# A change to a kernel

A Trainium2 kernel in Tile for eight cores. Each change is traced through the code before it is run; then its result is given, and at the end why.

## The inputs

From the reference program:

~~~python
kernel_name = 'mk_adj_preln_d4_adj_r2_740d5d'
~~~

The reference program's inputs, by name, type and shape, before any split over the cores:

~~~text
x: bfloat16 [1354, 256]
adj: bfloat16 [1354, 1354]
L0_gnn_W_node: bfloat16 [256, 256]
L0_gnn_b_node: bfloat16 [256]
L0_gnn_K: bfloat16 [4, 256, 256]
L0_gnn_A_self: bfloat16 [4, 256]
L0_gnn_A_neigh: bfloat16 [4, 256]
L1_gnn_Wq: bfloat16 [256, 256]
L1_gnn_bq: bfloat16 [256]
L1_gnn_Wk: bfloat16 [256, 256]
L1_gnn_bk: bfloat16 [256]
L1_gnn_Wv: bfloat16 [256, 256]
L1_gnn_bv: bfloat16 [256]
L2_gnn_t: bfloat16 [1]
L2_gnn_weight: bfloat16 [256, 256]
L3_gnn_W: bfloat16 [256, 256]
L3_gnn_b: bfloat16 [256]
~~~

## The kernel

This version passes the check below.

~~~python
import concourse.bass as bass
from concourse import mybir
from concourse.expressions import smin
from concourse.replica_groups import get_cc_xor_peer_info
N, D = 1354, 256
NT = 11
TB = 112
KL = 106
NC = 8
G = [list(range(NC))]
F32 = mybir.dt.float32
BF = mybir.dt.bfloat16
ALU = mybir.AluOpType
ACT = mybir.ActivationFunctionType
AX = mybir.AxisListType
ENG = mybir.EngineType
BIG = 1.0e10
PAD = -1.0e20
VW = 258
def input_shard_spec():
    return {}
def kt(t):
    return 128 if t < 8 else (KL if t == NT - 1 else TB)
def kernel(tc, ins, outs):
    nc = tc.nc
    out = outs[0]
    with tc.tile_pool(name="sb", bufs=1) as P, \
            tc.tile_pool(name="ps", bufs=1, space=bass.MemoryType.PSUM) as Q:
        _body(tc, nc, ins, out, P, Q)
def _body(tc, nc, ins, out, P, Q):
    V, S, T, GP = nc.vector, nc.scalar, nc.tensor, nc.gpsimd
    def st(shape, dt, name):
        return P.tile(shape, dt, name=name, tag=name)
    def bank(tag, bufs, name, shape=(128, 512), dt=F32):
        return Q.tile(list(shape), dt, name=name, tag=tag, bufs=bufs)
    def agg(name, shape=(128, 512), dt=F32):
        return bank("agg", 2, name, shape, dt)
    def wo(name, shape=(128, 512), dt=F32):
        return bank("wo", 1, name, shape, dt)
    def pb(name, shape=(128, 512), dt=F32):
        return bank("pb", 1, name, shape, dt)
    xA = st([128, D], BF, "xA")
    xB = st([42, D], BF, "xB")
    aA = st([128, 1360], BF, "aA")
    aB = st([42, 1360], BF, "aB")
    x, adj = ins["x"], ins["adj"]
    kk = st([128, 4, 2, D], BF, "kk")
    def wload(name, key, eng=nc.sync):
        t = st([128, 2, D], BF, name)
        eng.dma_start(out=t[:], in_=ins[key].rearrange("(c p) f -> p c f", p=128))
        return t
    def kload(eng, h):
        eng.dma_start(out=kk[:, h:h + 2].rearrange("p h c f -> p (h c) f"),
                      in_=ins["L0_gnn_K"][h:h + 2].rearrange("h (c p) f -> p (h c) f", p=128))
    kload(nc.sync, 0)
    wn = wload("wn", "L0_gnn_W_node", GP)
    pid_s = nc.sync.partition_id()
    pid_a = nc.scalar.partition_id()
    sB = pid_s * 42 + 1024
    sC = smin(pid_s * 42 + 1060, 1348)
    nc.scalar.dma_start(out=xA[:], in_=x[bass.ds(pid_a * 128, 128), :])
    nc.sync.dma_start(out=aA[:, 0:N], in_=adj[bass.ds(pid_s * 128, 128), :])
    S.preload_act_table_set("natural_log_exp_and_others")
    nc.sync.dma_start(out=xB[0:36, :], in_=x[bass.ds(sB, 36), :])
    nc.sync.dma_start(out=xB[36:42, :], in_=x[bass.ds(sC, 6), :])
    kload(nc.sync, 2)
    nc.sync.dma_start(out=aB[0:36, 0:N], in_=adj[bass.ds(sB, 36), :])
    nc.sync.dma_start(out=aB[36:42, 0:N], in_=adj[bass.ds(sC, 6), :])
    bnode = st([128, 2], BF, "bnode")
    nc.sync.dma_start(out=bnode[:], in_=ins["L0_gnn_b_node"].rearrange("(c p) -> p c", p=128))
    wall = st([128, 12, D], BF, "wall")
    late = st([128, 4], BF, "late")
    wq, wk, wv, w2, w3 = (wall[:, 2 * z:2 * z + 2] for z in range(5))
    bv_b, b3_b, bq, ts_b = wall[:, 10], wall[:, 11], late[:, 0:2], late[:, 2:3]
    eps5 = st([128, 1], F32, "eps5")
    V.memset(eps5[:], 1e-5)
    eps8 = st([128, 1], F32, "eps8")
    V.memset(eps8[:], 1e-8)
    ones = st([128, 512], BF, "ones")
    V.memset(ones[:], 1.0)
    V.memset(aA[:, N:], PAD)
    V.memset(aB[:, N:], PAD)
    tA = st([128, 3, 128], BF, "tA")
    tB = st([42, 3, 128], BF, "tB")
    V.memset(tA[:, :, TB:], PAD)
    V.memset(tB[:, :, TB:], PAD)
    pR2 = st([128, 3, 128], BF, "pR2")
    V.memset(pR2[:, :, TB:], 0.0)
    vA = st([128, VW], BF, "vA")
    vB = st([42, VW], BF, "vB")
    V.memset(vA[:, D:], 1.0)
    V.memset(vB[:, D:], 1.0)
    ident = st([128, 128], BF, "ident")
    GP.affine_select(out=ident[:], in_=ones[:, 0:128], pattern=[[-1, 128]], compare_op=ALU.is_equal,
                     fill=0.0, base=0, channel_multiplier=1)
    ident2 = st([128, 128], BF, "ident2")
    order = tc.manual_schedule(engines={ENG.PE, ENG.DVE, ENG.Activation})
    order.__enter__()
    def spin(name, n, cols=512):
        ps = agg(f"spin_{name}")
        for _ in range(n):
            T.matmul(ps[:, 0:cols], lhsT=ones[:, 0:128], rhs=ones[:, 0:cols], start=True, stop=True)
    class Norm:
        def __init__(self, k, n):
            self.k, self.n = k, n
            self.mv = st([n, 2], F32, f"mv{k}")
            self.s6 = st([n, 6], F32, f"s6{k}")
            self.lnv = st([n, 1], F32, f"lnv{k}")
            self.rs = st([n, 1], F32, f"rs{k}")
            self.tmp = st([n, D], BF, f"tmp{k}")
            self.h = st([n, D], BF, f"h{k}")
        def stats(self, src):
            self.stats_first(src)
            self.stats_last()
        def stats_first(self, src):
            self.src = src
            V.bn_stats(self.s6[:], src)
        def stats_last(self):
            V.bn_aggr(self.mv[:], self.s6[:])
        def rstd(self):
            S.activation(self.lnv[:], self.mv[:, 1:2], ACT.Ln, bias=eps5[0:self.n, :])
            S.activation(self.rs[:], self.lnv[:], ACT.Exp, scale=-0.5)
        def center(self):
            V.tensor_scalar(self.tmp[:], self.src, self.mv[:, 0:1], 0.0, ALU.subtract, ALU.max)
        def finish(self, scale=None, parts=1):
            w = D // parts
            for z in range(parts):
                V.tensor_scalar(self.h[:, z * w:(z + 1) * w], self.tmp[:, z * w:(z + 1) * w], self.rs[:, 0:1], scale,
                                ALU.mult, ALU.bypass if scale is None else ALU.mult)
    LA = [Norm(f"{k}A", 128) for k in range(4)]
    LB = [Norm(f"{k}B", 42) for k in range(4)]
    ROWS_A = "R p f -> S p R f"
    ROWS_B = "R (k p) f -> S (R p) k f"
    def gather(k, hA, hB):
        eA = [st([128, 8, 128], BF, f"eA{k}{c}") for c in range(2)]
        eB = st([128, 3, D], BF, f"eB{k}")
        with tc.collective(replica_groups=G, shared_outs=[eA[0][:], eA[1][:], eB[:]], sems=3) as cc:
            incs = [cc.remote_dma_broadcast_einops(eA[c][:], hA[:, c * 128:(c + 1) * 128], remote_sem=cc.sems[c],
                                                   repeat=ROWS_A) for c in range(2)]
            iB = cc.remote_dma_broadcast_einops(eB[0:TB], hB, remote_sem=cc.sems[2], repeat=ROWS_B, sizes={"k": 3})
            for c in range(2):
                cc.wait_inc(cc.sems[c], incs[c], acquire=[eA[c][:]])
            cc.wait_inc(cc.sems[2], iB, acquire=[eB[:]])
        return eA, eB
    def rows(e, t, c):
        return e[0][c][:, t, :] if t < 8 else e[1][0:kt(t), t - 8, c * 128:(c + 1) * 128]
    def agg_part(ps, e, w, c, lo, hi, t0, t1):
        for t in range(t0, t1):
            T.matmul(ps, lhsT=rows(e, t, c), rhs=w[0:kt(t), t, lo:hi], start=t == 0, stop=t == NT - 1)
    def aggregate_A(k, e, w, mid=None, between=None):
        g = st([128, 2, 128], BF, f"gA{k}")
        p0, p1 = agg(f"pa0{k}"), agg(f"pa1{k}")
        agg_part(p0[:, 0:128], e, w, 0, 0, 128, 0, 8)
        if between:
            between()
        agg_part(p1[:, 0:128], e, w, 1, 0, 128, 0, 8)
        if mid:
            mid()
        agg_part(p0[:, 0:128], e, w, 0, 0, 128, 8, NT)
        V.tensor_copy(g[:, 0, :], p0[:, 0:128])
        agg_part(p1[:, 0:128], e, w, 1, 0, 128, 8, NT)
        S.copy(g[:, 1, :], p1[:, 0:128])
        return g
    def aggregate_B(k, e, w):
        ps = pb(f"pagB{k}")
        agg_part(ps[:, 0:42], e, w, 0, 128, 170, 0, NT)
        agg_part(ps[:, 64:106], e, w, 1, 128, 170, 0, NT)
        return ps
    def evac_B(k, ps):
        g = st([128, 2, 42], BF, f"gB{k}")
        S.copy(g[:], ps[:, 0:128].rearrange("p (c i) -> p c i", c=2)[:, :, 0:42])
        return g
    def project(ps, g, w, start=True, stop=True):
        for c in range(2):
            T.matmul(ps, lhsT=g[:, c, :], rhs=w[:, c, :], start=start and c == 0, stop=stop and c == 1)
    def transpose_w(w, name, tile_fn, copy):
        ps = tile_fn(f"pst_{name}", (128, 2, 2, 128), BF)
        for a in range(2):
            for c in range(2):
                T.transpose(ps[:, c, a, :], w[:, a, c * 128:(c + 1) * 128], ident[:])
        t = st([128, 2, D], BF, name)
        copy(t[:].rearrange("p c f -> p (c f)"), ps[:].rearrange("p c a f -> p (c a f)"))
        return t
    def krq(a):
        return a.rearrange("p (r k q) -> p k r q", r=8, k=3)
    def as_krq(t):
        return t[:, :, 0:TB].rearrange("p k (r q) -> p k r q", r=8)
    def cols(main, tail, t):
        return main[:, t * 128:(t + 1) * 128] if t < 8 else tail[:, t - 8, :]
    def load_T(ps, main, tail, n, w, t0, t1, idn, stop):
        base = t0 // 4 * 4 if n == 128 else 0
        last = min(base + 4, NT) if n == 128 else NT
        for t in range(t0, t1):
            T.matmul(ps[:, (t - base) * w:(t - base + 1) * w], lhsT=cols(main, tail, t), rhs=idn[0:n, 0:w],
                     start=t == base, stop=stop and t == last - 1, skip_group_check=True)
    SPAN = [(0, 4), (4, 8), (8, NT)]
    def ti(ap, n, i):
        return ap[:, 0:n * i].rearrange("p (t i) -> p t i", i=i)
    def add_diag(ps, dg, n, w, cnt):
        T.matmul(ps[:, 0:cnt * w], lhsT=ones[0:n, 0:128], rhs=dg[:].unsqueeze(1).to_broadcast([n, cnt, w]),
                 start=False, stop=True, skip_group_check=True)
    class Tree:
        def __init__(self, a, n):
            self.a, self.n = a, n
            self.f = [st([n, w], BF, f"f{w}_{n}") for w in (677, 339, 170)]
            self.nm = st([n, 1], F32, f"nm0{n}")
            self.dg = st([n, n], BF, f"dg0{n}")
        def step(self, k, eng=None):
            a, f, eng = self.a, self.f, eng or V
            if k == 0:
                eng.tensor_tensor(f[0][:], a[:, 0:677], a[:, 677:1354], ALU.max)
            elif k == 1:
                eng.tensor_tensor(f[1][:], f[0][:, 0:339], f[0][:, 338:677], ALU.max)
            elif k == 2:
                eng.tensor_tensor(f[2][:], f[1][:, 0:170], f[1][:, 169:339], ALU.max)
            elif k == 3:
                V.tensor_reduce(self.nm[:], f[2][:], axis=AX.X, op=ALU.max, negate=True)
            else:
                V.tensor_scalar(self.dg[:], ident[0:self.n, 0:self.n], self.nm[:, 0:1], None, ALU.mult)
    trA, trB = Tree(aA, 128), Tree(aB, 42)
    kbar = st([128, 2, D], BF, "kbar")
    psk = pb("psk")
    def ksum(h):
        T.matmul(psk[:], lhsT=ident[:], rhs=kk[:, h].rearrange("p c f -> p (c f)"), start=h == 0, stop=h == 3)
    spin("head", 6)
    V.tensor_tensor(ident2[:], ident[:], ident[:], ALU.add)
    LA[0].stats(xA[:])
    LA[0].rstd()
    LA[0].center()
    ksum(0)
    ksum(1)
    p0T = st([128, NT, 170], BF, "p0T")
    b0 = [bank("big", 3, f"p0A{b}") for b in range(3)]
    S.copy(as_krq(tA), krq(aA[:, 1024:1360]))
    trA.step(0)
    LA[0].finish()
    trA.step(1)
    for b, (t0, t1) in enumerate(SPAN):
        load_T(b0[b], aA, tA, 128, 128, t0, t1, ident, False)
    aT = st([128, NT, 170], BF, "aT")
    def evac_T(ps, b):
        t0, t1 = SPAN[b]
        S.copy(aT[:, t0:t1, 0:128], ti(ps, t1 - t0, 128))
    evac_T(b0[0], 0)
    wnT = transpose_w(wn, "wnT", wo, S.copy)
    LB[0].stats_first(xB[:])
    trA.step(2)
    LB[0].stats_last()
    trA.step(3)
    LB[0].rstd()
    ksum(2)
    ksum(3)
    b0B = bank("bigB", 1, "p0B")
    load_T(b0B, aB, tB, 42, 42, 0, 8, ident, False)
    trA.step(4)
    LB[0].center()
    LB[0].finish()
    V.memset(wall[0:1, :, 0:1], 0.0)
    V.memset(late[0:1, :], 0.0)
    S.activation(kbar[:].rearrange("p c f -> p (c f)"), psk[:], ACT.Copy, scale=0.25)
    for b, (t0, t1) in enumerate(SPAN):
        add_diag(b0[b], trA.dg, 128, 128, t1 - t0)
        S.activation(p0T[:, t0:t1, 0:128], ti(b0[b], t1 - t0, 128), ACT.Exp, scale=BIG)
    wc = st([128, 2, D], BF, "wc")
    ps = wo("pswc", (128, 2, D))
    for dch in range(2):
        for e in range(2):
            T.matmul(ps[:, dch, :], lhsT=wnT[:, e, dch * 128:(dch + 1) * 128], rhs=kbar[:, e, :],
                     start=e == 0, stop=e == 1)
    S.copy(wc[:].rearrange("p c f -> p (c f)"), ps[:].rearrange("p c f -> p (c f)"))
    e0 = gather(0, LA[0].h, LB[0].h[:])
    for w, key in ((wq, "L1_gnn_Wq"), (wk, "L1_gnn_Wk")):
        nc.sync.dma_start(out=w, in_=ins[key].rearrange("(c p) f -> p c f", p=128))
    nc.sync.dma_start(out=bq, in_=ins["L1_gnn_bq"].rearrange("(c p) -> p c", p=128))
    nc.sync.dma_start(out=wv, in_=ins["L1_gnn_Wv"].rearrange("(c p) f -> p c f", p=128))
    nc.sync.dma_start(out=bv_b, in_=ins["L1_gnn_bv"][:].partition_broadcast(128))
    nc.sync.dma_start(out=w2, in_=ins["L2_gnn_weight"].rearrange("(c p) f -> p c f", p=128))
    nc.sync.dma_start(out=ts_b, in_=ins["L2_gnn_t"][:].partition_broadcast(128))
    nc.sync.dma_start(out=w3, in_=ins["L3_gnn_W"].rearrange("(c p) f -> p c f", p=128))
    nc.sync.dma_start(out=b3_b, in_=ins["L3_gnn_b"][:].partition_broadcast(128))
    V.tensor_copy(as_krq(tB), krq(aB[:, 1024:1360]))
    for k in range(5):
        trB.step(k)
    def rowsum(ps, w, lo, hi):
        for t in range(NT):
            T.matmul(ps, lhsT=w[0:kt(t), t, lo:hi], rhs=ones[0:kt(t), 0:1], start=t == 0, stop=t == NT - 1)
    bc_b = st([128, D], F32, "bc_b")
    gA = st([128, 2, 128], BF, "gA0")
    p0, p1 = agg("pa00"), agg("pa10")
    pgB = bank("big", 3, "pagB0")
    psbc = pb("psbc")
    for b, (t0, t1) in enumerate(SPAN):
        agg_part(p0[:, 0:128], e0, p0T, 0, 0, 128, t0, t1)
        if b == 2:
            V.tensor_copy(gA[:, 0, :], p0[:, 0:128])
        agg_part(p1[:, 0:128], e0, p0T, 1, 0, 128, t0, t1)
    for e in range(2):
        T.matmul(psbc[:, 0:D], lhsT=bnode[:, e:e + 1].to_broadcast([128, 128]), rhs=kbar[:, e, :],
                 start=e == 0, stop=e == 1)
    S.copy(gA[:, 1, :], p1[:, 0:128])
    S.copy(bc_b[:], psbc[:, 0:D])
    rowsum(pgB[:, 256:257], p0T, 0, 128)
    pA = wo("pA0")
    rcA = st([128, 1], F32, "rcA")
    V.reciprocal(rcA[:], pgB[:, 256:257])
    project(pA[:, 0:D], gA, wc)
    load_T(b0B, aB, tB, 42, 42, 8, NT, ident, False)
    add_diag(b0B, trB.dg, 42, 42, NT)
    S.activation(p0T[:, :, 128:170], ti(b0B, NT, 42), ACT.Exp, scale=BIG)
    t0A = st([128, D], F32, "t0A")
    x1A = st([128, D], F32, "x1A")
    V.scalar_tensor_tensor(t0A[:], pA[:, 0:D], rcA[:, 0:1], bc_b[:], ALU.mult, ALU.add)
    V.scalar_tensor_tensor(x1A[:], t0A[:], 0.0, xA[:], ALU.max, ALU.add)
    rcB = st([42, 1], F32, "rcB")
    t0B = st([42, D], F32, "t0B")
    x1B = st([42, D], F32, "x1B")
    LA[1].stats(x1A[:])
    mqk = st([128, 2, D], BF, "mqk")
    cqs = st([128, 2], F32, "cqs")
    psm = bank("big", 3, "psm", (128, 2, D))
    for dch in range(2):
        for e in range(2):
            T.matmul(psm[:, dch, :], lhsT=wq[:, e, dch * 128:(dch + 1) * 128], rhs=wk[:, e, :],
                     start=e == 0, stop=e == 1)
    psc = agg("psc")
    for dch in range(2):
        for e in range(2):
            T.matmul(psc[:, dch:dch + 1], lhsT=wk[:, e, dch * 128:(dch + 1) * 128], rhs=bq[:, e:e + 1],
                     start=e == 0, stop=e == 1)
    agg_part(pgB[:, 0:42], e0, p0T, 0, 128, 170, 0, NT)
    agg_part(pgB[:, 64:106], e0, p0T, 1, 128, 170, 0, NT)
    rowsum(pA[0:42, 256:257], p0T, 128, 170)
    gB = st([128, 2, 42], BF, "gB0")
    V.tensor_copy(gB[:], pgB[:, 0:128].rearrange("p (c i) -> p c i", c=2)[:, :, 0:42])
    LA[1].rstd()
    S.activation(cqs[:], psc[:, 0:2], ACT.Copy, scale=1.0 / 16.0)
    S.copy(mqk[:].rearrange("p c f -> p (c f)"), psm[:].rearrange("p c f -> p (c f)"))
    LA[1].center()
    V.reciprocal(rcB[:], pA[0:42, 256:257])
    LA[1].finish(parts=2)
    pB = pb("pB0")
    project(pB[0:42, 0:D], gB, wc)
    CH = [(0, 512), (512, 1024), (1024, 1360)]
    def transpose_h(k, h, n):
        hT = st([128, 2, n], BF, f"hT{k}{n}")
        ps = agg(f"pst{k}{n}", (128, 2, n), BF)
        for c in range(2):
            T.transpose(ps[:, c, :], h[:, c * 128:(c + 1) * 128], ident[0:n, 0:n])
        S.copy(hT[:], ps[:])
        return hT
    hTA = st([128, 2, 128], BF, "hT1128")
    psh = [agg(f"pst1128{c}", (128, 128), BF) for c in range(2)]
    for c in range(2):
        T.transpose(psh[c][:], LA[1].h[:, c * 128:(c + 1) * 128], ident[:])
        S.copy(hTA[:, c, :], psh[c][:])
    wvT = st([128, 2, D], BF, "wvT")
    pwv = bank("bigB", 1, "pst_wvT", (128, 2, 2, 128), BF)
    for a in range(2):
        for c in range(2):
            T.transpose(pwv[:, c, a, :], wv[:, a, c * 128:(c + 1) * 128], ident[:])
    S.copy(wvT[:].rearrange("p c f -> p (c f)"), pwv[:].rearrange("p c a f -> p (c a f)"))
    V.scalar_tensor_tensor(t0B[:], pB[0:42, 0:D], rcB[:, 0:1], bc_b[0:42, :], ALU.mult, ALU.add)
    V.scalar_tensor_tensor(x1B[:], t0B[:], 0.0, xB[:], ALU.max, ALU.add)
    psA = [bank("big", 3, f"psA{b}") for b in range(3)]
    def load_A(b):
        lo, hi = CH[b]
        T.matmul(psA[b][:, 0:hi - lo], lhsT=ident2[:], rhs=aA[:, lo:hi], start=True, stop=False, skip_group_check=True)
    load_A(0)
    qA = st([128, 2, 128], BF, "qA")
    qB = st([128, 2, 42], BF, "qB")
    def queries(hT, n, q, mid=None):
        pq = [agg(f"psq{n}{c}") for c in range(2)]
        for c in range(2):
            for e in range(2):
                T.matmul(pq[c][:, 0:n], lhsT=mqk[:, e, c * 128:(c + 1) * 128], rhs=hT[:, e, :],
                         start=e == 0, stop=e == 1)
        for c in range(2):
            S.activation(q[:, c, :], pq[c][:, 0:n], ACT.Identity, bias=cqs[:, c:c + 1], scale=1.0 / 16.0)
            if mid and c == 0:
                mid()
    LB[1].stats(x1B[:])
    queries(hTA, 128, qA, LB[1].rstd)
    load_A(1)
    load_A(2)
    psv = pb("psv")
    project(psv[:, 0:D], hTA, wvT)
    LB[1].center()
    LB[1].finish()
    eTA = [st([128, 8, 128], BF, f"eTA{c}") for c in range(2)]
    eTB = st([128, 8, 2, 42], BF, "eTB")
    eVA = st([128, 8, VW], BF, "eVA")
    eVB = st([128, 3, VW], BF, "eVB")
    flat = "p c f -> p (c f)"
    nm3 = st([128, 3], F32, "nm3")
    rs3 = st([128, 3], F32, "rs3")
    f3 = st([128, 3], F32, "f3c")
    nmx = st([128, 1], F32, "nmx")
    pr3 = st([128, 3], F32, "pr3")
    den = st([128, 1], F32, "den")
    rrA = st([128, 1], F32, "rrA")
    F3 = st([128, 3], F32, "F3")
    pR = st([128, 2, 512], BF, "pR")
    pT = st([128, NT, 170], BF, "pT")
    pmB = st([128, 42], BF, "pmB")
    nmB = st([42, 1], F32, "nmB")
    dB = st([42, 42], BF, "dB")
    x2A = st([128, D], F32, "x2A")
    x2B = st([42, D], F32, "x2B")
    rrB = st([42, 1], F32, "rrB")
    xvA = st([128, D], F32, "xvA")
    xvB = st([42, D], F32, "xvB")
    GP.tensor_tensor(xvA[:], x1A[:], bv_b, ALU.add)
    GP.tensor_tensor(xvB[:], x1B[:], bv_b[0:42], ALU.add)
    y1 = st([128, D], F32, "y1")
    y2 = st([128, D], F32, "y2")
    def scoresA(b, c):
        lo, hi = CH[b]
        rhs = eTA[c][:, 4 * b:4 * b + 4, :] if b < 2 else eTB[:, :, c, :]
        T.matmul(psA[b][:, 0:hi - lo], lhsT=qA[:, c, :], rhs=rhs, start=False, stop=c == 1, skip_group_check=True)
    def maxA(b):
        lo, hi = CH[b]
        V.tensor_reduce(nm3[:, b:b + 1], psA[b][:, 0:hi - lo], axis=AX.X, op=ALU.max, negate=True)
    def expA(b):
        if b < 2:
            S.activation(pR[:, b, :], psA[b][:, 0:512], ACT.Exp, bias=nm3[:, b:b + 1], accum_out=rs3[:, b:b + 1])
        else:
            S.activation(as_krq(pR2), krq(psA[b][:, 0:336]), ACT.Exp, bias=nm3[:, b:b + 1], accum_out=rs3[:, b:b + 1])
    def key_tile(t, c):
        return eTA[c][:, t, :] if t < 8 else tail[:, c, t - 8, :]
    def scoresB(t0, t1):
        for t in range(t0, t1):
            m = 128 if t < 8 else TB
            for c in range(2):
                T.matmul(psB[0:m, t * 42:(t + 1) * 42], lhsT=key_tile(t, c), rhs=qB[:, c, :],
                         start=False, stop=False, skip_group_check=True)
    def flip(b, copy):
        t0, t1 = SPAN[b]
        ps = bank("big", 3, f"pT{b}", (128, t1 - t0, 128), BF)
        for u in range(t1 - t0):
            T.transpose(ps[:, u, :], pR[:, b, u * 128:(u + 1) * 128] if b < 2 else pR2[:, u, :], ident[:])
        copy(pT[:, t0:t1, 0:128], ps[:])
    def vrow(t, w):
        return eVA[:, t, 0:w] if t < 8 else eVB[0:kt(t), t - 8, 0:w]
    outs_b = []
    def attend(b):
        t0, t1 = SPAN[b]
        for t in range(t0, t1):
            T.matmul(outs_b[b][:, 0:D], lhsT=pT[0:kt(t), t, 0:128], rhs=vrow(t, D), start=t == t0, stop=t == t1 - 1)
    tail = st([128, 2, 3, TB], BF, "tail")
    with tc.collective(replica_groups=G, shared_outs=[eTA[0][:], eTA[1][:], eTB[:], eVA[:], eVB[:]], sems=5) as cc:
        sT0, sT1, s1, s2, s3 = cc.sems
        iT = [cc.remote_dma_broadcast_einops(eTA[c][:], hTA[:, c, :], remote_sem=cc.sems[c], repeat=ROWS_A)
              for c in range(2)]
        cc.wait_inc(sT0, iT[0], acquire=[eTA[0][:]])
        scoresA(0, 0)
        hTB = transpose_h(1, LB[1].h, 42)
        S.copy(vA[:, 0:D], psv[:, 0:D])
        scoresA(1, 0)
        i1 = cc.remote_dma_broadcast_einops(eTB[:].rearrange("p r c f -> p r (c f)"), hTB[:].rearrange(flat),
                                            remote_sem=s1, repeat=ROWS_A)
        i2 = cc.remote_dma_broadcast_einops(eVA[:], vA[:], remote_sem=s2, repeat=ROWS_A)
        cc.wait_inc(sT1, iT[1], acquire=[eTA[1][:]])
        cc.wait_inc(s1, i1, acquire=[eTB[:]])
        ts_f = st([128, 1], F32, "ts_f")
        ts1 = st([128, 1], F32, "ts1")
        w2t = st([128, 2, D], BF, "w2t")
        w2s = st([128, 2, D], BF, "w2s")
        V.tensor_copy(ts_f[:], ts_b)
        V.tensor_scalar(ts1[:], ts_b, -1.0, 1.0, ALU.mult, ALU.add)
        V.tensor_scalar(w2t[:], w2, ts_f[:, 0:1], None, ALU.mult)
        V.tensor_scalar(w2s[:], w2, ts1[:, 0:1], None, ALU.mult)
        scoresA(0, 1)
        maxA(0)
        scoresA(1, 1)
        maxA(1)
        queries(hTB, 42, qB)
        psB = bank("bigB", 1, "psB")
        load_T(psB, aB, tB, 42, 42, 0, NT, ident2, False)
        psw = wo("psw")
        project(psw[0:42, 0:D], hTB, wvT)
        scoresA(2, 0)
        scoresA(2, 1)
        expA(0)
        expA(1)
        V.tensor_copy(tail[:].rearrange("p c k (r q) -> p c k r q", r=8),
                      eTB[:].rearrange("p r c (k q) -> p c k r q", k=3))
        maxA(2)
        expA(2)
        V.tensor_copy(vB[:, 0:D], psw[0:42, 0:D])
        V.tensor_reduce(nmx[:], nm3[:], axis=AX.X, op=ALU.min)
        outs_b += [agg("po0"), agg("po1"), wo("po2")]
        scoresB(0, 8)
        flip(0, V.tensor_copy)
        i3 = cc.remote_dma_broadcast_einops(eVB[0:TB], vB[:], remote_sem=s3, repeat=ROWS_B, sizes={"k": 3})
        cc.wait_inc(s2, i2, acquire=[eVA[:]])
        cc.wait_inc(s3, i3, acquire=[eVB[:]])
    S.activation(f3[:], nm3[:], ACT.Exp, bias=nmx[:, 0:1], scale=-1.0)
    scoresB(8, NT)
    V.tensor_reduce(pmB[:], psB[:, 0:NT * 42].rearrange("p (t i) -> p i t", i=42), axis=AX.X, op=ALU.max)
    flip(1, S.copy)
    V.scalar_tensor_tensor(pr3[:], f3[:], 1.0, rs3[:], ALU.mult, ALU.mult, accum_out=den[:])
    V.reciprocal(rrA[:], den[:])
    attend(0)
    flip(2, S.copy)
    V.tensor_scalar(F3[:], f3[:], rrA[:, 0:1], None, ALU.mult)
    psm = pb("psmxB", (42, 128), BF)
    T.transpose(psm[:], pmB[:], ident[:])
    V.tensor_reduce(nmB[:], psm[:], axis=AX.X, op=ALU.max, negate=True)
    S.activation(dB[:], ident[0:42, 0:42], ACT.Copy, scale=nmB[:, 0:1])
    V.scalar_tensor_tensor(y1[:], outs_b[0][:, 0:D], F3[:, 0:1], xvA[:], ALU.mult, ALU.add)
    attend(1)
    V.scalar_tensor_tensor(y2[:], outs_b[1][:, 0:D], F3[:, 1:2], y1[:], ALU.mult, ALU.add)
    attend(2)
    add_diag(psB, dB, 42, 42, NT)
    for lo, hi in ((0, 6), (6, NT)):
        S.activation(pT[:, lo:hi, 128:170], ti(psB, NT, 42)[:, lo:hi, :], ACT.Exp)
    V.scalar_tensor_tensor(x2A[:], outs_b[2][:, 0:D], F3[:, 2:3], y2[:], ALU.mult, ALU.add)
    psT = [bank("big", 3, f"paT{b}") for b in (1, 2)]
    load_T(psT[0], aA, tA, 128, 128, 4, 8, ident, True)
    evac_T(psT[0], 1)
    poB = pb("poB")
    for c in range(2):
        for t in range(NT):
            v = eVA[:, t, c * 128:(c + 1) * 128] if t < 8 else eVB[0:kt(t), t - 8, c * 128:(c + 1) * 128]
            T.matmul(poB[:, 64 * c:64 * c + 42], lhsT=v, rhs=pT[0:kt(t), t, 128:170], start=t == 0, stop=t == NT - 1)
    oT = st([128, 2, 42], BF, "oT")
    S.copy(oT[:], poB[:, 0:128].rearrange("p (c i) -> p c i", c=2)[:, :, 0:42])
    poS = wo("poS")
    rowsum(poS[0:42, 0:1], pT, 128, 170)
    poX = pb("poX", (42, 2, 128), BF)
    LA[2].stats(x2A[:])
    LA[2].rstd()
    LA[2].center()
    for c in range(2):
        T.transpose(poX[:, c, :], oT[:, c, :], ident[:])
    load_T(psT[1], aA, tA, 128, 128, 8, NT, ident, True)
    spin("s2", 1)
    V.reciprocal(rrB[:], poS[0:42, 0:1])
    V.scalar_tensor_tensor(x2B[:], poX[:].rearrange("p c f -> p (c f)"), rrB[:, 0:1], xvB[:], ALU.mult, ALU.add)
    for z in range(2):
        S.activation(LA[2].h[:, z * 128:(z + 1) * 128], LA[2].tmp[:, z * 128:(z + 1) * 128], ACT.Copy, scale=LA[2].rs[:, 0:1])
    LB[2].stats(x2B[:])
    evac_T(psT[1], 2)
    h2TA = transpose_h(2, LA[2].h, 128)
    LB[2].rstd()
    LB[2].center()
    LB[2].finish()
    def split(src, n):
        hi = st([n, D], BF, f"xhi{n}")
        lo = st([n, D], BF, f"xlo{n}")
        GP.tensor_copy(hi[:], src)
        GP.tensor_tensor(lo[:], src, hi[:], ALU.subtract)
        return hi, lo
    xA2 = split(x2A[:], 128)
    e2 = gather(2, LA[2].h, LB[2].h[:])
    xB2 = split(x2B[:], 42)
    ps = bank("bigB", 1, "paTB")
    load_T(ps, aB, tB, 42, 42, 0, NT, ident, True)
    S.copy(aT[:, :, 128:170], ti(ps, NT, 42))
    pA = wo("pA2")
    for z in range(2):
        T.matmul(pA[:, 0:D], lhsT=ident[:], rhs=xA2[z][:], start=z == 0, stop=False)
    project(pA[:, 0:D], h2TA, w2s, False, False)
    ldg = st([128, 2], F32, "ldg")
    dis = st([128, 2], F32, "dis")
    psd = bank("big", 3, "psd")
    def degree(z, lo, n):
        rowsum(psd[0:n, z:z + 1], aT, lo, lo + n)
        S.activation(ldg[0:n, z:z + 1], psd[0:n, z:z + 1], ACT.Ln, bias=eps8[0:n, :])
        S.activation(dis[0:n, z:z + 1], ldg[0:n, z:z + 1], ACT.Exp, scale=-0.5)
    disA, disB = dis[:, 0:1], dis[0:42, 1:2]
    degree(0, 0, 128)
    pB = bank("big", 3, "pB2")
    pgB = pb("pagB2")
    hTb = st([128, 2, 42], BF, "h2TB")
    def turn_B():
        ps = bank("big", 3, "pst2B", (128, 2, 42), BF)
        for c in range(2):
            T.transpose(ps[:, c, :], LB[2].h[:, c * 128:(c + 1) * 128], ident[0:42, 0:42])
        S.copy(hTb[:], ps[:])
    gA = aggregate_A(2, e2, aT, None, turn_B)
    for z in range(2):
        T.matmul(pB[0:42, 0:D], lhsT=ident[0:42, 0:42], rhs=xB2[z][:], start=z == 0, stop=False)
    project(pA[:, 0:D], gA, w2t, False, True)
    LA[3].stats(pA[:, 0:D])
    agg_part(pgB[:, 0:42], e2, aT, 0, 128, 170, 0, NT)
    agg_part(pgB[:, 64:106], e2, aT, 1, 128, 170, 0, NT)
    gB = evac_B(2, pgB)
    LA[3].rstd()
    project(pB[0:42, 0:D], hTb, w2s, False, False)
    LA[3].center()
    project(pB[0:42, 0:D], gB, w2t, False, True)
    degree(1, 128, 42)
    LA[3].finish(disA)
    LB[3].stats(pB[0:42, 0:D])
    LB[3].rstd()
    LB[3].center()
    LB[3].finish(disB)
    e3 = gather(3, LA[3].h, LB[3].h[:])
    spin("s3", 3)
    w3T = transpose_w(w3, "w3T", pb, V.tensor_copy)
    xbA = st([128, D], F32, "xb3A")
    xbB = st([42, D], F32, "xb3B")
    V.tensor_tensor(xbA[:], pA[:, 0:D], b3_b, ALU.add)
    V.tensor_tensor(xbB[:], pB[0:42, 0:D], b3_b[0:42], ALU.add)
    gA = aggregate_A(3, e3, aT)
    pgB = pb("pagB3")
    agg_part(pgB[:, 0:42], e3, aT, 0, 128, 170, 0, NT)
    pA = wo("pA3")
    project(pA[:, 0:D], gA, w3T)
    yA = st([128, D], BF, "yA")
    V.scalar_tensor_tensor(yA[:], pA[:, 0:D], disA, xbA[:], ALU.mult, ALU.add)
    agg_part(pgB[:, 64:106], e3, aT, 1, 128, 170, 0, NT)
    gB = evac_B(3, pgB)
    pB = pb("pB3")
    project(pB[0:42, 0:D], gB, w3T)
    yB = st([42, D], BF, "yB")
    V.scalar_tensor_tensor(yB[:], pB[0:42, 0:D], disB, xbB[:], ALU.mult, ALU.add)
    order.__exit__(None, None, None)
    eA = st([128, 8, D], BF, "eA4")
    eB = st([42, 8, D], BF, "eB4")
    out_A = out[0:1024, :].rearrange("(t p) f -> p t f", p=128)
    out_B = out[1024:1318, :].rearrange("(t p) f -> p t f", p=42)
    PIECES = ((0, 44), (44, 88), (88, 128))
    with tc.collective(replica_groups=G, shared_outs=[eA[:], eB[:]], sems=4) as cc:
        cc.wait_entry_barrier(synchronizes=[eA[:], eB[:]])
        for arm in tc.SwitchCoreId([ENG.Pool, ENG.SP, ENG.Activation]):
            rank = arm.logical % NC
            base = arm.logical - rank
            routes = [get_cc_xor_peer_info(base + r, r, node_id_4=arm.node_id_4) for r in range(NC)]
            if rank:
                to = dict(pid=routes[rank].peer_pid, routing_id=routes[rank].peer_routing_id,
                          dma_engine_mask=routes[rank].peer_dma_mask)
                for h, (lo, hi) in enumerate(PIECES):
                    cc.remote_dma(eA[lo:hi, rank, :], yA[lo:hi, :], remote_sem=cc.sems[h], **to)
                cc.remote_dma(eB[:, rank, :], yB[:], remote_sem=cc.sems[3], **to)
            else:
                total = sum(r.peer_dma_mask.bit_count() for r in routes[1:])
                nc.scalar.dma_start(out=out[0:128, :], in_=yA[:])
                for h, (lo, hi) in enumerate(PIECES):
                    cc.wait_inc(cc.sems[h], total, acquire=[eA[lo:hi]])
                    nc.sync.dma_start(out=out_A[lo:hi, 1:8, :], in_=eA[lo:hi, 1:8, :])
                nc.scalar.dma_start(out=out[1024:1066, :], in_=yB[:])
                cc.wait_inc(cc.sems[3], total, acquire=[eB[:]])
                nc.scalar.dma_start(out=out_B[:, 1:7, :], in_=eB[:, 1:7, :])
                nc.sync.dma_start(out=out[1318:1354, :], in_=eB[0:36, 7, :])
~~~

## The check

Each version is built for the chip and then run in the instruction-level simulator with its race detector on. The run must end, and the outputs must be finite and agree with the reference within bounds. A version can fail by a data race, a semaphore race, a deadlock, NaN or inf, wrong values, a read of memory that it has not written, or a refusal by the build. The simulator fills memory that was never written with NaN and refuses most reads of bytes that still belong to an earlier tile. Tile gives a tile its slot at its first write; tiles of one tag take their slots in the order in which the code first writes them, while other ready work may be reordered; a deadlock over slots is found when the kernel is built.

## Change 1, to the kernel above

~~~diff
--- before.py
+++ after.py
@@ -426,7 +426,7 @@
         else:
             S.activation(as_krq(pR2), krq(psA[b][:, 0:336]), ACT.Exp, bias=nm3[:, b:b + 1], accum_out=rs3[:, b:b + 1])
     def key_tile(t, c):
-        return eTA[c][:, t, :] if t < 8 else tail[:, c, t - 8, :]
+        return eTA[c][:, t, :] if t < 8 else eTB[:, :, c, (t - 8) * 14:(t - 7) * 14]
     def scoresB(t0, t1):
         for t in range(t0, t1):
             m = 128 if t < 8 else TB
@@ -446,7 +446,6 @@
         t0, t1 = SPAN[b]
         for t in range(t0, t1):
             T.matmul(outs_b[b][:, 0:D], lhsT=pT[0:kt(t), t, 0:128], rhs=vrow(t, D), start=t == t0, stop=t == t1 - 1)
-    tail = st([128, 2, 3, TB], BF, "tail")
     with tc.collective(replica_groups=G, shared_outs=[eTA[0][:], eTA[1][:], eTB[:], eVA[:], eVB[:]], sems=5) as cc:
         sT0, sT1, s1, s2, s3 = cc.sems
         iT = [cc.remote_dma_broadcast_einops(eTA[c][:], hTA[:, c, :], remote_sem=cc.sems[c], repeat=ROWS_A)
@@ -482,15 +481,13 @@
         scoresA(2, 1)
         expA(0)
         expA(1)
-        V.tensor_copy(tail[:].rearrange("p c k (r q) -> p c k r q", r=8),
-                      eTB[:].rearrange("p r c (k q) -> p c k r q", k=3))
+        V.tensor_copy(vB[:, 0:D], psw[0:42, 0:D])
         maxA(2)
         expA(2)
-        V.tensor_copy(vB[:, 0:D], psw[0:42, 0:D])
+        outs_b += [agg("po0"), agg("po1"), wo("po2")]
+        flip(0, V.tensor_copy)
         V.tensor_reduce(nmx[:], nm3[:], axis=AX.X, op=ALU.min)
-        outs_b += [agg("po0"), agg("po1"), wo("po2")]
         scoresB(0, 8)
-        flip(0, V.tensor_copy)
         i3 = cc.remote_dma_broadcast_einops(eVB[0:TB], vB[:], remote_sem=s3, repeat=ROWS_B, sizes={"k": 3})
         cc.wait_inc(s2, i2, acquire=[eVA[:]])
         cc.wait_inc(s3, i3, acquire=[eVB[:]])
~~~

### Trace

1. Hunks in order.
 - `key_tile`, t >= 8: the stationary operand becomes `eTB[:, :, c, (t - 8) * 14:(t - 7) * 14]` in place of `tail[:, c, t - 8, :]`.
 - The allocation of `tail` (SBUF, own tag) goes.
 - The DVE copy `eTB` -> `tail` goes. `V.tensor_copy(vB[:, 0:D], psw[0:42, 0:D])` moves up before `maxA(2)`. `outs_b +=` and `flip(0, V.tensor_copy)` move up before the `nmx` reduce and `scoresB(0, 8)`. Tags concerned: `big`, `bigB`, `agg`, `wo`. Semaphore calls stay in place.

2. Are the values the same? The old copy set tail[p, c, k, r*14+q] = eTB[p, r, c, k*14+q]. The new slice at t=8 takes columns 0:14, at t=9 14:28, at t=10 28:42, each over r = 0..7. Free order is r then q, giving index r*14+q. The 42 columns are exhausted at t=10, so nothing runs out of bounds. Every column of `psB` receives the same key as before.

3. Is the operand legal? Its shape is [128, 8, 14], 112 columns, with steps 84 and 1 in elements. `scoresB` has m = TB = 112, so the output is `psB[0:112, t*42:(t+1)*42]`, and `rhs=qB[:, c, :]` is [128, 42]. The partition comes from dim 0 with one row per step; later dims step inside the row of 8*2*42 = 672 elements. The Trainium skill's SBUF page describes an engine operand as a start address with step/count pairs of a 4-D layout, so two free dims fit. The tensor-engine page gives fast weight load only for 128 weights, and 112 is outside that, so its chunk-step condition is not involved. The file already passes a three-dimensional `rhs=eTB[:, :, c, :]` against a flat output; whether the builder flattens a stationary operand the same way is not printed, and remains as a residual risk.

4. Who writes `eTB` before PE reads it? `i1` broadcasts into it, and `cc.wait_inc(s1, i1, acquire=[eTB[:]])` stands before `scoresA(2, 0)`, which reads it on PE. `scoresB(8, NT)` comes later on the same manually ordered PE stream, after the collective block. Does leaving the block end the tile's life? `attend(0)` reads `eVA` after the same block, and `eTB` has a tag of its own that no later tile takes. No later broadcast targets it either, so the read meets landed bytes.

5. Was the removed copy carrying a wait that others need? It made DVE observe `eTB`; the next DVE instructions are the `vB` copy, which needs `psw`, and `maxA(2)`, which needs `scoresA(2, 1)`. Each is a tracked dependency of its own. `tail` has no remaining reader: the `tail` in `cols` and `load_T` is a parameter name.

6. Does the new order form a cycle? PE: `project(psw)`, `scoresA(2, *)`, four transposes of `flip(0)`, `scoresB(0, 8)`. ACT: `queries` evacuations, `expA(0)`, `expA(1)`, `expA(2)`. DVE: `vB` copy, `maxA(2)`, copy of `pT0`, `nmx`. The transposes need `pR[:, 0, :]` from `expA(0)`, which needs `maxA(0)`, long issued. `expA(2)` needs `maxA(2)`, which precedes the flip copy on DVE. The flip copy needs only the transposes. Nothing earlier in these chains waits on `scoresB(0, 8)` or on `nmx`; `f3` on ACT follows both. All edges point forward.

7. Slots: `pT0` takes a `big` buffer, three of which hold `psA[0..2]`. `psA[0]` is last read by `expA(0)`, so its slot frees without `scoresB`. The order of first writes in `big` stays psA0, psA1, psA2, pT0, pT1, pT2. `po0`, `po1` and `po2` are only named at `outs_b +=`; their first writes remain in `attend`, after the `psq` evacuations and, for `wo`, after `psw` is read into `vB`. `pT0` holds 4*128 bf16 = 1024 bytes, half a bank.

8. `vB` and sends: `i3` reads `vB[:]` after its copy, with the ones columns set by the early memset. `s3` is still met by `i3` alone. `psB` lives in `bigB`, away from the `pT0` bank, and its first reader `pmB` still follows `scoresB(8, NT)`.

9. No fault emerges. The riskiest access is the strided stationary read of `eTB` after the block; `cc.wait_inc(s1, i1, acquire=[eTB[:]])` orders it, and the index arithmetic of step 2 keeps its values. A build refusal of the two-free-dim stationary operand is the only leftover possibility. The forecast is a pass.

Verdict before the run: it passes the check (chance of passing: 85 in 100).

### Result

The version was refused by the build.

~~~text
AssertionError: matmul: the stationary operand (lhsT) lowers to [[672, 128], [84, 8], [1, 14]], which must be a [K, M] pattern with exactly one free dimension (got 3 dims including the partition dim); slice or rearrange lhsT so its free dims merge (the compiler back end: "RHS AP can only have one free dimension")
~~~

## Trying a fix

Step 3 left this refusal open. `key_tile` gives [84, 8] ranks and [1, 14] columns beside [672, 128], two free dimensions. Sending the keys in (q, k, c) order makes the rank step 84 = 14 * 6, so both merge into [6, 112] without restoring `tail`.

~~~diff
--- before.py
+++ after.py
@@ -365,5 +365,6 @@
     def load_A(b):
         lo, hi = CH[b]
-        T.matmul(psA[b][:, 0:hi - lo], lhsT=ident2[:], rhs=aA[:, lo:hi], start=True, stop=False, skip_group_check=True)
+        rhs = aA[:, lo:hi] if b < 2 else tA[:, :, 0:TB]
+        T.matmul(psA[b][:, 0:hi - lo], lhsT=ident2[:], rhs=rhs, start=True, stop=False, skip_group_check=True)
     load_A(0)
     qA = st([128, 2, 128], BF, "qA")
@@ -388,5 +389,6 @@
     LB[1].finish()
     eTA = [st([128, 8, 128], BF, f"eTA{c}") for c in range(2)]
-    eTB = st([128, 8, 2, 42], BF, "eTB")
+    eTB = st([128, TB, 3, 2], BF, "eTB")
+    hTI = st([128, 84], BF, "hTI")
     eVA = st([128, 8, VW], BF, "eVA")
     eVB = st([128, 3, VW], BF, "eVB")
@@ -416,5 +418,5 @@
     def scoresA(b, c):
         lo, hi = CH[b]
-        rhs = eTA[c][:, 4 * b:4 * b + 4, :] if b < 2 else eTB[:, :, c, :]
+        rhs = eTA[c][:, 4 * b:4 * b + 4, :] if b < 2 else eTB[:, :, :, c].rearrange("p x k -> p k x")
         T.matmul(psA[b][:, 0:hi - lo], lhsT=qA[:, c, :], rhs=rhs, start=False, stop=c == 1, skip_group_check=True)
     def maxA(b):
@@ -425,7 +427,8 @@
             S.activation(pR[:, b, :], psA[b][:, 0:512], ACT.Exp, bias=nm3[:, b:b + 1], accum_out=rs3[:, b:b + 1])
         else:
-            S.activation(as_krq(pR2), krq(psA[b][:, 0:336]), ACT.Exp, bias=nm3[:, b:b + 1], accum_out=rs3[:, b:b + 1])
+            S.activation(pR2[:, :, 0:TB], psA[b][:, 0:336].rearrange("p (k x) -> p k x", k=3), ACT.Exp,
+                         bias=nm3[:, b:b + 1], accum_out=rs3[:, b:b + 1])
     def key_tile(t, c):
-        return eTA[c][:, t, :] if t < 8 else eTB[:, :, c, (t - 8) * 14:(t - 7) * 14]
+        return eTA[c][:, t, :] if t < 8 else eTB[:, :, t - 8, c]
     def scoresB(t0, t1):
         for t in range(t0, t1):
@@ -454,7 +457,9 @@
         scoresA(0, 0)
         hTB = transpose_h(1, LB[1].h, 42)
+        V.tensor_copy(hTI[:].rearrange("p (q k c) -> p c k q", k=3, c=2),
+                      hTB[:].rearrange("p c (k q) -> p c k q", k=3))
         S.copy(vA[:, 0:D], psv[:, 0:D])
         scoresA(1, 0)
-        i1 = cc.remote_dma_broadcast_einops(eTB[:].rearrange("p r c f -> p r (c f)"), hTB[:].rearrange(flat),
+        i1 = cc.remote_dma_broadcast_einops(eTB[:].rearrange("p (r q) k c -> p r (q k c)", r=8), hTI[:],
                                             remote_sem=s1, repeat=ROWS_A)
         i2 = cc.remote_dma_broadcast_einops(eVA[:], vA[:], remote_sem=s2, repeat=ROWS_A)
~~~

The stationary operand becomes one run of 112 elements with step 6. `psA[2]` now takes adjacency, scores and exponentials in the order (k, r, q), the order of `tA` and `pR2`, and `eVB` still matches. The broadcast keeps 8 by 84 elements per partition. `hTI` adds 168 bytes per partition. The remaining risks are the two-free-dimension moving operands, whose rank the old `eTB` operand already had, and the reordered flip. Chance of passing: 84 in 100.

The patched version passed the check.

The run confirms that the build accepts the step-6 stationary slice and the two-free-dimension moving operands, and that the new key order keeps the values; the patched version was not run on a chip. It cures the fault and adds no `cc.wait_inc`. It gives up part of the saved work: a small DVE copy into `hTI` now precedes send `i1`. The name `flat` is left without a reader and could go.

## Why change 1 failed

For a plain matmul, one without `perf_mode=DoubleRow`, the build requires the stationary operand to be a [K, M] pattern with exactly one free dimension; the rule comes from its message. Two free dims that each have a count above 1 merge only where the outer step equals the inner step times the inner count, which the changed `key_tile` does not meet. Before the change, `tail[:, c, t - 8, :]` was 112 adjacent elements, so the copy into `tail` did the gather that `lhsT` may not express.

On a chip. The build refuses this version, so no program exists and nothing reaches a chip.

The trace in hindsight. Step 3 computed the right steps and the right 112 columns, then went wrong on legality. It rested on the general 4-D operand layout and concluded that "two free dims fit". A general layout does not say what one operand role accepts.

The passing code that it compared with, `eTB[:, :, c, :]` in `scoresA`, is a `rhs`, the moving operand, and shows nothing about `lhsT`. Step 3 noted that gap and step 9 kept it as a leftover, yet the chance stayed at 85.

The printed code held a hint: the passing kernel makes a DVE copy from `eTB` into `tail` before it uses those keys as `lhsT`, while it feeds `eTB` directly as `rhs`. That is evidence of the limit, not a statement of it.

Step 2's last sentence is loosely put: the keys of `lhsT` fall on the partitions of `psB`, and the columns are queries, though its index arithmetic holds. The refusal hid no second fault in the reordering that steps 6 to 8 traced: the patched version keeps it and passes.

To carry over. When a change feeds a new slice to a matmul as `lhsT`, compute its [step, count] pairs and check that the free dims merge into one; a multi-dim slice accepted as `rhs` is no evidence for `lhsT`.
